# A change to a kernel

A Trainium2 kernel in raw Bass. Each change is traced through the code before it is run; then its result is given, and at the end why.

## The kernel

This version passes the check below. Parts that the changes do not touch are left out, as marked.

~~~python
from contextlib import ExitStack
import concourse.bass as bass
from concourse import mybir
ALU = mybir.AluOpType
ACT = mybir.ActivationFunctionType
AX = mybir.AxisListType
F32 = mybir.dt.float32
F32R = mybir.dt.float32r
U32 = mybir.dt.uint32
I32 = mybir.dt.int32
P = 128
BANK = 512
LN_EPS = 1e-5
def kernel_body(nc, x, ctx_t, wq, bq_t, wk, bk_t, wv, bv_t, wo, bo, router_w, router_b,
                                w1, b1_t, w2, b2, out):
    B, NQ, D = x.shape
    DC, NK = ctx_t.shape[1:]
    T = B * NQ
    TT = T // P
    KD = D // P
    KC = DC // P
    HEADS, HD = 16, D // 16
# ... lines 23 to 26 left out
    E, _, HID = w1.shape
# ... lines 28 to 34 left out
    KEYS_EVEN = [n + n % 2 for n in KEYS]
# ... lines 36 to 48 left out
    HG = HID // (4 * P)
    HT = HID // P
    TOP_K = 2
    BLOCK = 2 * P
    BT = BLOCK // P
    assert T <= 2 * BLOCK
    MAX_BLOCKS = (TOP_K * T + (E - 1) * (BLOCK - 1)) // BLOCK + 1
    TABLE = MAX_BLOCKS + 1
# ... lines 57 to 60 left out
    with ExitStack() as stack:
        def sb(name, shape, dt, where=stack):
            return where.enter_context(nc.sbuf_tensor(name, shape, dt))
        def sem(name):
            return stack.enter_context(nc.semaphore(name))
        ps = stack.enter_context(nc.psum_tensor("ps", [P, 8, BANK], F32))
        SCORE_BANK, PROJ_BANK, PV_BANK = 0, 4, 7
        ident = sb("ident", [P, P], F32)
# ... lines 69 to 133 left out
        w_raw = [None, place("w_raw1", [P, 2, 4, BANK], F32, moe)]
        w_hi = [place("w_hi0", [P, 2, 4, BANK], F32R, moe)]
        w_lo = [place("w_lo0", [P, 2, 4, BANK], F32R, moe)]
        h_f32 = place("h_f32", [P, 2 * BLOCK], F32, moe)
        h_hi = place("h_hi", [P, 2 * BLOCK], F32R, moe)
# ... lines 139 to 151 left out
        sel_t = place("sel_t", [P, BT, T], F32R, moe)
        xg_hi = place("xg_hi", [P, KD, BLOCK], F32R, moe)
        xg_lo = place("xg_lo", [P, KD, BLOCK], F32R, moe)
        h_pre = place("h_pre", [P, BANK], F32, moe)
        pad_to(LOW, "moe_pad", moe)
        acc = place("acc", [P, TT, D], F32, moe)
        w_raw[0] = place("w_raw0", [P, 2, 4, BANK], F32, moe)
# ... lines 159 to 167 left out
        y_hi = place("y_hi", [P, BT, D], F32R, moe)
        y_lo = place("y_lo", [P, BT, D], F32R, moe)
# ... lines 170 to 176 left out
        before = place("before", [P, P], F32, moe)
        slot_no = place("slot_no", [P, BLOCK], F32, moe)
        b1_cur = sb("b1_cur", [P, 1, HT], F32, moe)
# ... lines 180 to 202 left out
        rank_e = sb("rank_e", [P, E, TT], F32, moe)
# ... lines 204 to 211 left out
        base = sb("base", [P, TABLE], F32, moe)
        table_f = sb("table_f", [P, TABLE + 1], F32, moe)
        table = sb("table", [P, TABLE + 1], I32, moe)
# ... lines 215 to 220 left out
        x_loaded, wq_loaded, bias_loaded, wkv_loaded = sem("x_loaded"), sem("wq_loaded"), sem("bias_loaded"), sem("wkv_loaded")
        ctx_loaded = [sem(f"ctx_loaded{i}") for i in range(2)]
        q_loaded, wo_loaded = sem("q_loaded"), sem("wo_loaded")
        x1_loaded, bo_loaded, small_loaded = sem("x1_loaded"), sem("bo_loaded"), sem("small_loaded")
        w1_loaded = [sem(f"w1_loaded{i}") for i in range(2)]
        w2_loaded = [sem(f"w2_loaded{i}") for i in range(2)]
        out_stored = sem("out_stored")
        q_stored = sem("q_stored")
        zeroed, ident_ready, psum_zeroed = sem("zeroed"), sem("ident_ready"), sem("psum_zeroed")
        wq_high, wq_split, wkv_high, wkv_split = sem("wq_high"), sem("wq_split"), sem("wkv_high"), sem("wkv_split")
        q_ready, q_done = sem("q_ready"), sem("q_done")
        var_ready, sd_ready, xn_ready = sem("var_ready"), sem("sd_ready"), sem("xn_ready")
        xt_ready, xt_high, xt_split = sem("xt_ready"), sem("xt_high"), sem("xt_split")
        vector_step = sem("vector_step")
        qbd_high, qbd_ready = sem("qbd_high"), sem("qbd_ready")
        ctx_high, ctx_split = sem("ctx_high"), sem("ctx_split")
        proj_ready, proj_high, proj_split = sem("proj_ready"), sem("proj_high"), sem("proj_split")
        scores_ready, part_max, negmax_ready = sem("scores_ready"), sem("part_max"), sem("negmax_ready")
        exp_done, total_ready, rinv_ready, diag_ready = sem("exp_done"), sem("total_ready"), sem("rinv_ready"), sem("diag_ready")
        pv_added, pv_pieces, rows_taken = sem("pv_added"), sem("pv_pieces"), sem("rows_taken")
        pt_ready, pt_high, pt_split = sem("pt_ready"), sem("pt_high"), sem("pt_split")
        pv_ready, pv_taken = sem("pv_ready"), sem("pv_taken")
        wo_high, wo_split, ot_high, ot_split = sem("wo_high"), sem("wo_split"), sem("ot_high"), sem("ot_split")
        x1_product = sem("x1_product")
        rw_high, rw_split, numbers_ready = sem("rw_high"), sem("rw_split"), sem("numbers_ready")
        logits_product, negtop_ready, eg_ready = sem("logits_product"), sem("negtop_ready"), sem("eg_ready")
        logits_t_ready, logits_turned, counts_taken = sem("logits_t_ready"), sem("logits_turned"), sem("counts_taken")
        gates_ready, gates_turned, gates_t_ready = sem("gates_ready"), sem("gates_turned"), sem("gates_t_ready")
        b2_product = sem("b2_product")
# ... lines 250 to 256 stand in the diff
        y_ready, y_high, y_split, scatter_ready = sem("y_ready"), sem("y_high"), sem("y_split"), sem("scatter_ready")
        y_taken = sem("y_taken")
        def job_no(b, s):
            return CHUNKS + STEPS * b + s
        KEY_UNITS = [0, 1]
        def unit_no(b, s, k):
            return HALF_UNITS + BATCH_UNITS * b + HALF_UNITS * (s // CHUNKS) + UNIT0[s % CHUNKS] + k
        def key_units_done(b, g):
# ... lines 265 to 272 stand in the diff
        EARLY = 3
        def units_of(s):
            half, c = (1 - s // CHUNKS) if s >= 0 else 0, s % CHUNKS
            units = [("values", TILE0[c] + i, half) for i in range(CHUNK_TILES[c])]
            for i in range(2):
                units.insert(KEY_UNITS[i], ("keys", 2 * half + i, c))
            return units
        def first_queries(quad, copy):
            to = (quad + 2 * copy) % HPG
            return (slice(HD * quad, HD * (quad + 1)), slice(HD * to, HD * (to + 1)), slice(quad // 2, STEPS, 2),
                    slice(NQ * (quad % 2), NQ * (quad % 2 + 1)))
        def x1_bank(t):
            return PROJ_BANK + t if t < TILES_BEFORE else t - TILES_BEFORE
        def h_cols(c):
# ... lines 287 to 292 stand in the diff
            return pe.matmul(acc_ap, a_lo, b_hi, start=False, stop=stop)
        block = stack.enter_context(nc.Block())
        @block.sync
        def _(sp):
            def load_ctx(b, c, slot):
                n = KEYS[c]
                sp.dma_start(ctx_raw[slot][:, :, 0:n],
                             ctx_view[b, :, :, KEY0[c]:KEY0[c] + n] if isinstance(b, int) else
                             ctx_view[bass.ds(b, 1), :, :, KEY0[c]:KEY0[c] + n].rearrange("o p c n -> (o p) c n")
                             ).then_inc(ctx_loaded[slot], 16)
            def load_queries(b):
                for half in range(2):
                    sp.dma_start(q_both[half * HALF:(half + 1) * HALF],
                                 q_dram.rearrange("(s p) t -> p s t", p=HALF)[:, :, bass.ds(b * NQ, NQ)]
# ... lines 307 to 350 left out
            def load_w1(e, g, slot):
                cols = slice(g * BANK, (g + 1) * BANK)
                src = w1_view[e, :, :, cols] if isinstance(e, int) else \
                    w1_view[bass.ds(e, 1), :, :, cols].rearrange("o p k h -> (o p) k h")
                sp.dma_start(w_raw[slot][:, 0], src).then_inc(w1_loaded[slot], 16)
            def load_w2(e, g, slot):
                src = w2_view[e, g] if isinstance(e, int) else \
                    w2_view[bass.ds(e, 1), g].rearrange("o p j d -> (o p) j d")
                sp.dma_start(w_raw[slot][:, 1], src).then_inc(w2_loaded[slot], 16)
# ... lines 360 to 363 left out
            load_w2(0, 1, 1)
            sp.wait_ge(table_ready, 1)
            blocks = sp.value_load(table[0:1, TABLE:TABLE + 1], min_val=1, max_val=MAX_BLOCKS)
            with sp.Fori(0, blocks) as b:
                expert = sp.value_load(table[0:1, bass.ds(b, 1)], min_val=0, max_val=E - 1)
# ... lines 369 to 377 stand in the diff
                sp.wait_ge(w2_loaded[i], 16 * (HG // 2 * blocks + 1))
            sp.wait_ge(y_taken, TT * (blocks + 1))
            sp.dma_start(out_rows, acc[:]).then_inc(out_stored, 16)
            sp.wait_ge(out_stored, 16)
        @block.gpsimd
        def _(pool):
            nc.gpsimd.memset(ident[:], 0.0).then_inc(zeroed, 1)
# ... lines 385 to 390 left out
            nc.gpsimd.affine_select(out=ident[:], in_=ident[:], compare_op=ALU.not_equal, fill=1.0, base=0,
                                    pattern=[[-1, P]], channel_multiplier=1).then_inc(ident_ready, 1)
            def split_ctx(job_plus_1, c, loaded, free=None):
                slot, n = c % 2, KEYS_EVEN[c]
                pool.wait_ge(ctx_loaded[slot], loaded)
                if free is not None:
                    pool.wait_ge(proj_ready, free)
                nc.gpsimd.tensor_tensor(ctx_hi[slot][:, :, 0:n], ctx_raw[slot][:, :, 0:n],
                                        no_query[:].rearrange("p (o i) -> p o i", o=1).broadcast_to([P, KC, n]),
                                        ALU.add).then_inc(ctx_high, 1)
                pool.wait_ge(ctx_high, job_plus_1)
                nc.gpsimd.tensor_tensor(ctx_lo[slot][:, :, 0:n], ctx_raw[slot][:, :, 0:n],
                                        ctx_hi[slot][:, :, 0:n].bitcast(F32), ALU.subtract).then_inc(ctx_split, 1)
            def place_queries(b, g):
                for half in range(2):
                    for quad in range(HPG):
                        rows, cols = slice(HD * quad, HD * (quad + 1)), slice(NQ * (quad % 2), NQ * (quad % 2 + 1))
# ... lines 408 to 436 left out
            with pool.Fori(0, B - 1) as b:
# ... lines 438 to 441 left out
            nc.gpsimd.iota(expert_no[:], pattern=[[1, E]], base=0, channel_multiplier=0,
# ... lines 443 to 445 left out
            nc.gpsimd.tensor_tensor(rw_lo[:], rw_raw[:], rw_hi[:].bitcast(F32), ALU.subtract).then_inc(rw_split, 1)
            nc.gpsimd.iota(slot_no[:], pattern=[[1, BLOCK]], base=0, channel_multiplier=0,
                           allow_small_or_imprecise_dtypes=True).then_inc(numbers_ready, 1)
            nc.gpsimd.iota(block_no[:], pattern=[[1, TABLE]], base=0, channel_multiplier=0,
# ... lines 450 to 471 stand in the diff
                nc.scalar.activation(warmed[:, i:i + 1], ones[:, 0:1], fn)
            act.wait_ge(zeroed, 6)
            warm(ACT.Sqrt, 0)
            act.wait_ge(wq_loaded, 16)
            nc.scalar.copy(wq_hi[:], wq_raw[:]).then_inc(wq_high, 1)
# ... lines 477 to 479 left out
            for k in range(KD):
                act.wait_ge(xt_ready, k + 1)
                nc.scalar.copy(xt0_hi[:, k, :], ps[:, k, :]).then_inc(xt_high, 1)
            def proj_high_part(unit, n, bank):
                kind, a, c = unit
                act.wait_ge(proj_ready, n + 1)
                if kind == "keys":
                    m = KEYS_EVEN[c]
                    for i in range(2):
                        rows = slice(i * HALF, (i + 1) * HALF)
                        last = nc.scalar.activation(k_mix[rows, 2 * a + i, KEY0[c]:KEY0[c] + m], ps[rows, bank, 0:m],
                                                    ACT.Identity, bias=bk_sb[rows, a:a + 1])
                    last.then_inc(proj_high, 1)
                else:
                    r, w, pairs = rows_of(a), D // 2, slice(c * STEPS // 2, (c + 1) * STEPS // 2)
                    nc.scalar.copy(v_mix[0:r, a, pairs, 0, :], ps[0:r, bank, 0:w].rearrange("p (s c) -> p s c", c=HALF)
# ... lines 496 to 503 left out
            nc.scalar.copy(wk_hi[:], wkv_raw[:, 0]).then_inc(wkv_high, 1)
            nc.scalar.copy(wv_hi[:], wkv_raw[:, 1]).then_inc(wkv_high, 1)
            act.wait_ge(bias_loaded, 48)
            for c in range(CHUNKS):
                job_high(None, c, range(UNITS[c]))
                if c == 0:
# ... lines 510 to 512 left out
                    for copy in range(2):
                        for quad in range(HPG):
                            src, to, pairs, cols = first_queries(quad, copy)
                            last = nc.scalar.copy(qbd_hi[to, pairs, cols], q_out[src, :, 0:NQ])
                    last.then_inc(qbd_high, GROUPS)
            def take_rows(b, s):
                act.wait_ge(pv_pieces, STEPS * b + s + 1)
                nc.scalar.copy(rinv_rows[:], ps[:, PV_BANK, 2 * P:3 * P]).then_inc(rows_taken, 1)
            def context_high(cols):
                for g in range(GROUPS):
                    nc.scalar.activation(ot_hi[:, g, cols], ot_raw[:, g, cols], ACT.Identity,
                                         bias=bv_sb[:, g:g + 1]).then_inc(ot_high, 1)
            def step(b, s, before, last=False):
                act.wait_ge(negmax_ready, STEPS * b + s + 1)
                w = KEY0[FULL]
                nc.scalar.activation(probs[:, 0:w].rearrange("p (c k) -> p c k", c=FULL),
                                     ps[:, SCORE_BANK:SCORE_BANK + FULL, 0:KEYS[0]], ACT.Exp,
                                     bias=negmax[:, 0:1], accum_out=rowsum[:, 0:1]).then_inc(exp_done, 1)
                nc.scalar.activation(probs[:, w:NK], ps[:, SCORE_BANK + FULL, 0:KEYS[FULL]], ACT.Exp,
                                     bias=negmax[:, 0:1], accum_out=rowsum[:, 1:2]).then_inc(exp_done, 1)
                has_job = not (last and s >= CHUNKS)
                if before is not None:
# ... lines 535 to 537 left out
                for c in range(CHUNKS):
                    act.wait_ge(pt_ready, CHUNKS * (STEPS * b + s) + c + 1)
                    n = CHUNK_TILES[c]
                    nc.scalar.copy(pt_mix[:, TILE0[c]:TILE0[c] + n, 0, :],
# ... lines 542 to 545 left out
                if last and s == CHUNKS:
                    act.wait_ge(pv_taken, STEPS * (B - 1) + 1)
                    context_high(slice(0, TILES_BEFORE * P))
                if last and s == CHUNKS + 1:
                    act.wait_ge(wo_loaded, 16)
                    nc.scalar.copy(wo_hi[:], wo_raw[:]).then_inc(wo_high, 1)
            act.wait_ge(q_stored, 16)
            step(0, 0, None)
            with act.Fori(0, B - 1) as b:
                for s in range(1, STEPS):
                    step(b, s, (b, s - 1))
                step(b + 1, 0, (b, STEPS - 1))
            for s in range(1, STEPS):
                step(B - 1, s, (B - 1, s - 1), last=True)
# ... lines 560 to 573 stand in the diff
            warm(ACT.Exp, 3)
            for k in range(KD):
                act.wait_ge(xt_ready, KD + k + 1)
                nc.scalar.copy(xt_hi[:, k, :], ps[:, 4 + k, :]).then_inc(xt_high, 1)
            nc.scalar.copy(xn_hi[:], xn[:]).then_inc(xn_high, 1)
            act.wait_ge(negtop_ready, 1)
# ... lines 580 to 587 stand in the diff
                for k in range(KD):
                    act.wait_ge(gather_ready, KD * b + k + 1)
                    nc.scalar.copy(xg_hi[:, k, :], ps[:, 4 + k, 0:BLOCK]).then_inc(xg_high, 1)
            def take_sel_t(b):
                act.wait_ge(sel_turned, BT * b + 1)
                nc.scalar.copy(sel_t[:, 0, :], ps[:, 6, :]).then_inc(sel_t_taken[0], 1)
            gathered_high(0)
            act.wait_ge(wide_ready, 1)
            with act.Fori(0, blocks) as b:
                act.wait_ge(b1_set, b + 1)
                is_wide = act.value_load(wide[0:1, bass.ds(b, 1)], min_val=0, max_val=1)
                with act.If(is_wide > 0):
                    for c in range(HT):
                        act.wait_ge(h_ready, HT * b + c + 1)
                        for h in (h_f32, h_hi):
# ... lines 603 to 632 stand in the diff
                gathered_high(b + 1)
        @block.vector
        def _(dve):
            steps = [0]
            def step(ins):
                steps[0] += 1
                ins.then_inc(vector_step, 1)
                dve.wait_ge(vector_step, steps[0])
            def layernorm(src, dst, n):
# ... lines 642 to 644 left out
                nc.vector.tensor_scalar(ve[:], mv[:, :, 1], LN_EPS, None, ALU.add).then_inc(var_ready, 1)
# ... lines 646 to 648 left out
                step(nc.vector.tensor_tensor(sdn[:], sd[:], sq[:], ALU.add))
                step(nc.vector.tensor_scalar(sq[:], sdn[:], 0.5, None, ALU.mult))
                step(nc.vector.reciprocal(rstd[:], sq[:]))
                for t in range(TT):
                    nc.vector.tensor_scalar(dst[:, t, :], src[:, t, :], mv[:, t, 0:1], rstd[:, t:t + 1],
                                            ALU.subtract, ALU.mult).then_inc(xn_ready, 1)
# ... lines 655 to 661 left out
            nc.vector.tensor_tensor(wq_lo[:], wq_raw[:], wq_hi[:].bitcast(F32), ALU.subtract).then_inc(wq_split, 1)
            for k in range(KD):
                dve.wait_ge(xt_high, k + 1)
                nc.vector.tensor_tensor(xt0_lo[:, k, :], ps[:, k, :], xt0_hi[:, k, :].bitcast(F32),
                                        ALU.subtract).then_inc(xt_split, 1)
            for i, (hi, lo) in enumerate([(wk_hi, wk_lo), (wv_hi, wv_lo)]):
                dve.wait_ge(wkv_high, i + 1)
                nc.vector.tensor_tensor(lo[:], wkv_raw[:, i], hi[:].bitcast(F32), ALU.subtract).then_inc(wkv_split, 1)
            dve.wait_ge(bias_loaded, 48)
            for m in range(KD):
                dve.wait_ge(q_ready, m + 1)
                nc.vector.tensor_scalar(q_out[:, m, :], ps[:, 4 + m, :], bq_sb[:, m:m + 1], SCALE,
                                        ALU.add, ALU.mult).then_inc(q_done if m < KD - 1 else pv_taken, 1)
            def proj_low_part(unit, n, bank):
                kind, a, c = unit
                dve.wait_ge(proj_high, n + 1)
                if kind == "keys":
                    m = KEYS_EVEN[c]
                    cols = slice(KEY0[c], KEY0[c] + m)
# ... lines 681 to 687 left out
                else:
                    r, w, pairs = rows_of(a), D // 2, slice(c * STEPS // 2, (c + 1) * STEPS // 2)
                    nc.vector.tensor_tensor(v_mix[0:r, a, pairs, 1, :],
                                            ps[0:r, bank, 0:w].rearrange("p (s c) -> p s c", c=HALF),
                                            v_mix[0:r, a, pairs, 0, :].bitcast(F32), ALU.subtract).then_inc(proj_split, 1)
# ... lines 693 to 698 left out
            def take_context(b, s):
# ... lines 700 to 706 left out
                nc.vector.tensor_tensor(pv_sum[:], pv_high[:], pv_low[:], ALU.add).then_inc(pv_added, 1)
                dve.wait_ge(rows_taken, n + 1)
                dve.wait_ge(pv_added, n + 1)
                for h in range(2):
                    rows, cols = slice(HD * h, HD * (h + 1)), slice(NQ * h, NQ * (h + 1))
# ... lines 712 to 716 left out
            for c in range(CHUNKS):
                job_low(None, c, range(UNITS[c]))
                if c == 0:
                    dve.wait_ge(qbd_high, GROUPS)
                    for copy in range(2):
                        for quad in range(HPG):
                            src, to, pairs, cols = first_queries(quad, copy)
# ... lines 724 to 726 left out
            def context_low(cols, done):
                for g in range(GROUPS):
                    dve.wait_ge(ot_high, done + g + 1)
                    nc.vector.scalar_tensor_tensor(out=ot_lo[:, g, cols], in0=ot_raw[:, g, cols], scalar=bv_sb[:, g:g + 1],
                                                   in1=ot_hi[:, g, cols].bitcast(F32), op0=ALU.add,
                                                   op1=ALU.subtract).then_inc(ot_split, 1)
# ... lines 733 to 737 left out
            def softmax(b, s, before, last=False):
# ... lines 739 to 751 left out
                nc.vector.tensor_reduce(total[:], rowsum[:], AX.X, ALU.add).then_inc(total_ready, 1)
                for c in range(CHUNKS):
                    dve.wait_ge(pt_high, CHUNKS * n + c + 1)
                    m = CHUNK_TILES[c]
                    nc.vector.tensor_tensor(pt_mix[:, TILE0[c]:TILE0[c] + m, 1, :],
                                            ps[:, SCORE_BANK + c, 0:m * P].rearrange("p (t r) -> p t r", t=m),
                                            pt_mix[:, TILE0[c]:TILE0[c] + m, 0, :].bitcast(F32),
                                            ALU.subtract).then_inc(pt_split, 1)
# ... lines 760 to 762 left out
                    if c == 1:
                        dve.wait_ge(rinv_ready, n + 1)
                        nc.vector.tensor_scalar(rinv_diag[:], ident[:], rinv[:, 0:1], None,
# ... lines 766 to 768 left out
                if last and s == CHUNKS:
                    context_low(slice(0, TILES_BEFORE * P), 0)
                if last and s == CHUNKS + 1:
                    dve.wait_ge(wo_high, 1)
                    nc.vector.tensor_tensor(wo_lo[:], wo_raw[:], wo_hi[:].bitcast(F32), ALU.subtract
                                            ).then_inc(wo_split, 1)
                if last and s == CHUNKS + 2:
                    dve.wait_ge(x1_loaded, 16)
                    dve.wait_ge(bo_loaded, 16)
                    for t in range(TT):
                        step(nc.vector.tensor_tensor(acc[:, t, :], acc[:, t, :], bo_bc[:], ALU.add))
# ... lines 780 to 783 left out
            with dve.Fori(0, B - 1) as b:
                for s in range(1, STEPS):
                    softmax(b, s, (b, s - 1))
                softmax(b + 1, 0, (b, STEPS - 1))
            for s in range(1, STEPS):
                softmax(B - 1, s, (B - 1, s - 1), last=True)
            take_context(B - 1, STEPS - 1)
            context_low(slice(TILES_BEFORE * P, T), GROUPS)
# ... lines 792 to 808 stand in the diff
            nc.vector.tensor_copy(logits_t[:], ps[0:E, 0, :]).then_inc(logits_t_ready, 1)
            dve.wait_ge(logits_turned, 1)
            for t in range(TT):
                last = nc.vector.tensor_tensor(logits[:, t, :], ps[:, 1, t * E:(t + 1) * E], rb_bc[:], ALU.add)
            step(last)
# ... lines 814 to 824 left out
            for t in range(TT):
                last = nc.vector.scalar_tensor_tensor(out=keep[:, t, :], in0=expert_no[:], scalar=top_atf[:, t, 1:2],
                                                      in1=is_first[:, t, :], op0=ALU.is_equal, op1=ALU.add)
# ... lines 828 to 830 left out
            step(nc.vector.tensor_reduce(gsum[:], egk[:], AX.X, ALU.add))
# ... lines 832 to 849 left out
            def select(b, ranks, first_rank):
                nc.vector.tensor_scalar(key_cur[:], ranks, first_rank, None, ALU.subtract).then_inc(key_set, 1)
                dve.wait_ge(key_set, b + 1)
                for t in range(TT):
                    last = nc.vector.tensor_scalar(sel[:, t, :], slot_no[:], key_cur[:, 0, t:t + 1], None, ALU.is_equal)
                last.then_inc(sel_ready, 1)
# ... lines 856 to 865 left out
            step(nc.vector.scalar_tensor_tensor(out=sums[0][:, PAD:], in0=count, scalar=float(BLOCK), in1=some[:],
                                                op0=ALU.is_gt, op1=ALU.add))
            for i in range(3):
                d = 1 << i
                step(nc.vector.tensor_tensor(sums[i + 1][:, PAD:], sums[i][:, PAD:], sums[i][:, PAD - d:PAD - d + E],
                                             ALU.add))
            blocks_to = sums[3][:, PAD:].rearrange("p (o e) -> p o e", o=1).broadcast_to([P, TABLE, E])
            blocks_of = sums[0][:, PAD:].rearrange("p (o e) -> p o e", o=1).broadcast_to([P, TABLE, E])
            numbers = block_no[:].rearrange("p (b o) -> p b o", o=1).broadcast_to([P, TABLE, E])
            step(nc.vector.tensor_tensor(past[:], blocks_to, numbers, ALU.is_le))
            nc.vector.tensor_tensor(past_n[:], past[:], blocks_of, ALU.mult)
            step(nc.vector.tensor_reduce(owner[:], past[:], AX.X, ALU.add))
            nc.vector.tensor_scalar(table_f[:, 0:TABLE], owner[:], float(E - 1), None, ALU.min)
            step(nc.vector.tensor_copy(table_f[:, TABLE:TABLE + 1], sums[3][:, PAD + E - 1:PAD + E]))
            nc.vector.tensor_copy(table[:], table_f[:]).then_inc(table_ready, 1)
            step(nc.vector.tensor_reduce(start[:], past_n[:], AX.X, ALU.add))
            step(nc.vector.tensor_tensor(start2[:], block_no[:], start[:], ALU.subtract))
            step(nc.vector.tensor_scalar(base[:], start2[:], float(BLOCK), None, ALU.mult))
            step(nc.vector.tensor_tensor(owned[:], owner[:].rearrange("p (b o) -> p b o", o=1).broadcast_to([P, TABLE, E]),
                                         expert_no[:].rearrange("p (o e) -> p o e", o=1).broadcast_to([P, TABLE, E]),
                                         ALU.is_equal))
            step(nc.vector.tensor_tensor(owned_n[:], owned[:],
                                         count.rearrange("p (o e) -> p o e", o=1).broadcast_to([P, TABLE, E]), ALU.mult))
            step(nc.vector.tensor_reduce(left[:], owned_n[:], AX.X, ALU.add))
# ... lines 890 to 917 stand in the diff
                dve.wait_ge(y_taken, TT * (b + 1))
                nc.vector.tensor_copy(gate_cur[:], gates_e[:, bass.ds(expert, 1), :]).then_inc(gate_set, 1)
                is_wide = dve.value_load(wide[0:1, bass.ds(b, 1)], min_val=0, max_val=1)
                with dve.If(is_wide > 0):
                    for c in range(HT):
                        cols = h_cols(c)
# ... lines 924 to 938 stand in the diff
                                            ALU.subtract).then_inc(y_split, 1)
                gathered_low(b + 1)
                dve.wait_ge(gate_set, b + 1)
                for t in range(TT):
                    dve.wait_ge(scatter_ready, TT * b + t + 1)
                    bank = t if t < 2 else 2 + t
                    nc.vector.scalar_tensor_tensor(out=acc[:, t, :], in0=ps[:, bank, :], scalar=gate_cur[:, 0, t:t + 1],
                                                   in1=acc[:, t, :], op0=ALU.mult, op1=ALU.add).then_inc(y_taken, 1)
        @block.tensor
        def _(pe):
            def turn(src, bank0, n):
                pe.wait_ge(xn_ready, n)
                for k in range(KD):
                    for t in range(TT):
                        last = pe.transpose(ps[:, bank0 + k, t * P:(t + 1) * P], src[:, t, k * P:(k + 1) * P], ident[:])
# ... lines 954 to 964 left out
            def project(unit, n, bank):
                kind, a, c = unit
                for k in range(KC):
                    if kind == "keys":
                        slot, m, cols = c % 2, KEYS_EVEN[c], slice(a * P, (a + 1) * P)
                        last = three_pass(pe, ps[:, bank, 0:m], wk_hi[:, k, cols], wk_lo[:, k, cols],
                                          ctx_hi[slot][:, k, 0:m], ctx_lo[slot][:, k, 0:m], k == 0, k == KC - 1)
                    else:
                        chunk = max(i for i in range(CHUNKS) if TILE0[i] <= a)
                        slot, r, w = chunk % 2, rows_of(a), D // 2
                        keys = slice((a - TILE0[chunk]) * P, (a - TILE0[chunk]) * P + r)
                        cols = slice(c * w, (c + 1) * w)
# ... lines 977 to 979 left out
            def run_job(b, s, ks):
                for k in ks:
                    local = UNIT0[s % CHUNKS] + k
                    n = unit_no(b, s, k) if b is not None else local
                    if k == 0:
                        pe.wait_ge(ctx_split, job_no(b, s) + 1 if b is not None else s + 1)
# ... lines 986 to 1011 left out
            def step(b, s, before, last_batch=False):
# ... lines 1013 to 1016 left out
                for c in range(CHUNKS):
# ... lines 1018 to 1020 left out
                    cols = slice(KEY0[c], KEY0[c] + m)
# ... lines 1022 to 1061 left out
            for t in range(TT):
                last = pe.transpose(ps[:, 1, t * E:(t + 1) * E], logits_t[:, t * P:(t + 1) * P], ident[0:E, 0:E])
# ... lines 1064 to 1069 left out
            for t in range(TT):
                last = pe.transpose(ps[0:E, 3, t * P:(t + 1) * P], gates[:, t, :], ident[:])
            last.then_inc(gates_turned, 1)
            def gather(b, ks=range(KD)):
                pe.wait_ge(sel_ready, b + 1)
# ... lines 1075 to 1079 left out
                    last.then_inc(gather_ready, 1)
            def hidden(b, c):
                g, i = c // 4, c % 4
                if c >= 2:
                    pe.wait_ge(h_split, HT * b + c - 1)
# ... lines 1085 to 1091 stand in the diff
                                      xg_hi[:, k, :], xg_lo[:, k, :], k == 0, k == KD - 1)
# ... lines 1093 to 1099 stand in the diff
                for t in range(tiles):
                    first = c % 2 * BLOCK + t * P if tiles == BT else i * P
                    rows = slice(first, first + P)
                    last = three_pass(pe, ps[:, t, :], h_hi[:, rows], h_lo[:, rows],
# ... lines 1104 to 1111 stand in the diff
                    if t == 0:
                        pe.wait_ge(y_split, BT * (b + 1))
                    if t == 2:
                        pe.wait_ge(xg_low, KD * (b + 1) + 2)
                    rows = slice(t * P, (t + 1) * P)
                    for u in range(tiles):
                        pe.matmul(ps[:, bank, :], sel_t[:, u, rows], y_hi[:, u, :], start=(u == 0), stop=False)
                        last = pe.matmul(ps[:, bank, :], sel_t[:, u, rows], y_lo[:, u, :], start=False,
# ... lines 1120 to 1127 left out
            pe.wait_ge(table_ready, 1)
            blocks = pe.value_load(table[0:1, TABLE:TABLE + 1], min_val=1, max_val=MAX_BLOCKS)
            pe.wait_ge(y_taken, TT)
            pe.wait_ge(wide_ready, 1)
            def turn_sel(b):
                for u in range(BT):
                    for t in range(TT):
                        last = pe.transpose(ps[:, 6 + u, t * P:(t + 1) * P], sel[:, t, u * P:(u + 1) * P].bitcast(F32),
                                            ident[:])
                    last.then_inc(sel_turned, 1)
            def gather_next(b, ks):
                for i in range(BT):
                    pe.wait_ge(sel_t_taken[i], b + 1)
                gather(b + 1, ks)
            def wide_block(b):
                hidden(b, 0)
                turn_sel(b)
                for c in range(1, HT):
                    hidden(b, c)
                    outputs(b, c - 1, BT)
                outputs(b, HT - 1, BT)
                gather_next(b, range(KD))
                scatter(b, BT)
            def hidden_group(b, g):
# ... lines 1152 to 1158 stand in the diff
                                      w_lo[g % 2][:, 0, k, :], k == 0, k == KD - 1)
                last.then_inc(h_ready, 2)
            def turn_hidden(b, g):
                pe.wait_ge(h_high, HT * b + 4 * g + 2)
                for i in range(4):
                    cols = slice(i * P, (i + 1) * P)
                    last = pe.transpose(ps[:, 3, cols], h_pre[:, cols], ident[:])
                last.then_inc(h_ready, 2)
            def narrow_block(b):
                hidden_group(b, 0)
                turn_sel(b)
                turn_hidden(b, 0)
                for g in range(1, HG):
                    hidden_group(b, g)
                    for i in range(4):
# ... lines 1174 to 1176 left out
                for i in range(4):
                    outputs(b, 4 * (HG - 1) + i, 1)
                gather_next(b, range(KD - 1, KD))
                scatter(b, 1)
            with pe.Fori(0, blocks) as b:
                is_wide = pe.value_load(wide[0:1, bass.ds(b, 1)], min_val=0, max_val=1)
# ... lines 1183 to 1218 left out
~~~

## The check

Each version is built for the chip and then run in the instruction-level simulator with its race detector on. The run must end, and the outputs must be finite and agree with the reference within bounds. A version can fail by a data race, a semaphore race, a deadlock, NaN or inf, wrong values, a read of memory that it has not written, or a refusal by the build. The simulator fills memory that was never written with NaN and refuses most reads of bytes that still belong to an earlier tile.

## Change 1, to the kernel above

~~~diff
--- before.py
+++ after.py
@@ -250,7 +250,7 @@
         counts_product, table_ready, xn_high, xn_split = sem("counts_product"), sem("table_ready"), sem("xn_high"), sem("xn_split")
         wide_ready = sem("wide_ready")
         w1_high, w1_split, w2_high, w2_split = sem("w1_high"), sem("w1_split"), sem("w2_high"), sem("w2_split")
-        w_used, b1_set, gate_set, key_set, sel_ready = sem("w_used"), sem("b1_set"), sem("gate_set"), sem("key_set"), sem("sel_ready")
+        h_relu, b1_set, gate_set, key_set, sel_ready = sem("h_relu"), sem("b1_set"), sem("gate_set"), sem("key_set"), sem("sel_ready")
         sel_turned, sel_t_taken = sem("sel_turned"), [sem(f"sel_t_taken{i}") for i in range(BT)]
         gather_ready, xg_high, xg_low = sem("gather_ready"), sem("xg_high"), sem("xg_low")
         h_ready, h_high, h_split = sem("h_ready"), sem("h_high"), sem("h_split")
@@ -265,8 +265,8 @@
             return BATCH_UNITS * b + HALF_UNITS * (g // 2) + UNIT0[CHUNKS - 1] + KEY_UNITS[g % 2] + 1
         def value_units_done(b, s):
             return BATCH_UNITS * b + HALF_UNITS * (s // CHUNKS + 1)
-        AHEAD = 8
-        NEXT_FREE = 5
+        PIECES = 2
+        PIECE = 4 // PIECES
         LAST_UNITS = BATCH_UNITS * B
         TILES_BEFORE = 3
         assert TILES_BEFORE * P <= (B - 1) * NQ and TT == TILES_BEFORE + 1
@@ -287,6 +287,10 @@
             return slice(c % 2 * BLOCK, (c % 2 + 1) * BLOCK)
         def rows_of(t):
             return P if t < KT - 1 else KLAST
+        def pieces_done(b, group, piece):
+            return PIECES * (HG * b + group) + piece + 1
+        def piece_of(piece):
+            return slice(PIECE * piece, PIECE * (piece + 1))
         def three_pass(pe, acc_ap, a_hi, a_lo, b_hi, b_lo, start, stop):
             pe.matmul(acc_ap, a_hi, b_hi, start=start, stop=False)
             pe.matmul(acc_ap, a_hi, b_lo, start=False, stop=False)
@@ -369,9 +373,9 @@
                 expert_next = sp.value_load(table[0:1, bass.ds(b + 1, 1)], min_val=0, max_val=E - 1)
                 for g in range(HG):
                     owner_next = expert if g + 2 < HG else expert_next
-                    sp.wait_ge(w1_split, 4 * (HG * b + g + 1))
+                    sp.wait_ge(w1_split, pieces_done(b, g, PIECES - 1))
                     load_w1(owner_next, (g + 2) % HG, g % 2)
-                    sp.wait_ge(w2_split, 4 * (HG * b + g + 1))
+                    sp.wait_ge(w2_split, pieces_done(b, g, PIECES - 1))
                     load_w2(owner_next, (g + 2) % HG, g % 2)
             for i in range(2):
                 sp.wait_ge(w1_loaded[i], 16 * (HG // 2 * blocks + 1))
@@ -450,22 +454,8 @@
                            allow_small_or_imprecise_dtypes=True).then_inc(numbers_ready, 1)
             nc.gpsimd.affine_select(out=before[:], in_=ones[:], compare_op=ALU.is_gt, fill=0.0, base=0,
                                     pattern=[[1, P]], channel_multiplier=-1).then_inc(numbers_ready, 1)
-            def split_w1(part_no, j):
-                slot, i = j // 4 % 2, j % 4
-                pool.wait_ge(w1_high, part_no + 1)
-                nc.gpsimd.tensor_tensor(w_lo[slot][:, 0, i, :], w_raw[slot][:, 0, i, :],
-                                        w_hi[slot][:, 0, i, :].bitcast(F32), ALU.subtract).then_inc(w1_split, 1)
-            for j in range(4):
-                split_w1(j, j)
             pool.wait_ge(xn_high, 1)
             nc.gpsimd.tensor_tensor(xn_lo[:], xn[:], xn_hi[:].bitcast(F32), ALU.subtract).then_inc(xn_split, 1)
-            for j in range(4, AHEAD):
-                split_w1(j, j)
-            pool.wait_ge(table_ready, 1)
-            blocks = pool.value_load(table[0:1, TABLE:TABLE + 1], min_val=1, max_val=MAX_BLOCKS)
-            with pool.Fori(0, blocks) as b:
-                for c in range(HT):
-                    split_w1(HT * b + c + AHEAD, c + AHEAD)
         @block.scalar
         def _(act):
             def warm(fn, i):
@@ -560,14 +550,22 @@
             take_rows(B - 1, STEPS - 1)
             act.wait_ge(pv_taken, STEPS * B + 1)
             context_high(slice(TILES_BEFORE * P, T))
-            def split_w1_high(j, b=None):
-                slot, i = j // 4 % 2, j % 4
-                if i == 0:
-                    n = j // 8 + 1
-                    act.wait_ge(w1_loaded[slot], 16 * (HG // 2 * b + n if b is not None else n))
-                nc.scalar.copy(w_hi[slot][:, 0, i, :], w_raw[slot][:, 0, i, :]).then_inc(w1_high, 1)
-            for j in range(4):
-                split_w1_high(j)
+            def w1_high_piece(group, piece, b=0):
+                slot = group % 2
+                if piece == 0:
+                    act.wait_ge(w1_loaded[slot], 16 * (HG // 2 * b + group // 2 + 1))
+                nc.scalar.copy(w_hi[slot][:, 0, piece_of(piece), :], w_raw[slot][:, 0, piece_of(piece), :]
+                               ).then_inc(w1_high, 1)
+            def w2_high_piece(group, piece, b=0):
+                slot = group % 2
+                if piece == 0:
+                    act.wait_ge(w2_loaded[slot], 16 * (HG // 2 * b + group // 2 + 1))
+                nc.scalar.copy(w_hi[slot][:, 1, piece_of(piece), :], w_raw[slot][:, 1, piece_of(piece), :]
+                               ).then_inc(w2_high, 1)
+            for piece in range(PIECES):
+                w1_high_piece(0, piece)
+            for piece in range(PIECES):
+                w2_high_piece(0, piece)
             warm(ACT.Sqrt, 2)
             act.wait_ge(var_ready, 2)
             nc.scalar.activation(sd[:], ve[:], ACT.Sqrt).then_inc(sd_ready, 1)
@@ -580,8 +578,8 @@
             for t in range(TT):
                 last = nc.scalar.activation(eg[:, t, :], logits[:, t, :], ACT.Exp, bias=negtop[:, t:t + 1])
             last.then_inc(eg_ready, 1)
-            for j in range(4, AHEAD):
-                split_w1_high(j)
+            for piece in range(PIECES):
+                w1_high_piece(1, piece)
             act.wait_ge(table_ready, 1)
             blocks = act.value_load(table[0:1, TABLE:TABLE + 1], min_val=1, max_val=MAX_BLOCKS)
             def gathered_high(b):
@@ -603,30 +601,35 @@
                             last = nc.scalar.activation(h[:, h_cols(c)], ps[:, 2 + c % 2, 0:BLOCK], ACT.Relu,
                                                         bias=b1_cur[:, 0, c:c + 1])
                         last.then_inc(h_high, 1)
-                        if c + NEXT_FREE >= AHEAD:
-                            split_w1_high(c + NEXT_FREE, b)
+                        g = c // 4
+                        if c % 4 == 0 and g > 0:
+                            w1_high_piece(g + 1, 1, b)
+                        elif c % 4 == 1:
+                            w2_high_piece(g + 1, 0, b)
+                        elif c % 4 == 2:
+                            w2_high_piece(g + 1, 1, b)
+                        elif c % 4 == 3:
+                            w1_high_piece(g + 2, 0, b)
                         if c == 0:
                             take_sel_t(b)
+                    w1_high_piece(HG + 1, 1, b)
                 with act.Else():
                     for g in range(HG):
                         done = HT * b + 4 * g
                         act.wait_ge(h_ready, done + 2)
                         nc.scalar.copy(h_pre[:], ps[:, 2, :]).then_inc(h_high, 2)
-                        for i in range(3):
-                            if 4 * g + i + NEXT_FREE >= AHEAD:
-                                split_w1_high(4 * g + i + NEXT_FREE, b)
+                        for piece in range(PIECES):
+                            w1_high_piece(g + 2, piece, b)
                         if g == 0:
                             take_sel_t(b)
                         act.wait_ge(h_ready, done + 4)
-                        for h in (h_f32, h_hi):
-                            for i in range(4):
-                                cols = slice(i * P, (i + 1) * P)
-                                last = nc.scalar.activation(h[:, cols], ps[:, 3, cols], ACT.Relu,
-                                                            bias=b1_cur[:, 0, 4 * g + i:4 * g + i + 1])
+                        for i in range(4):
+                            cols = slice(i * P, (i + 1) * P)
+                            last = nc.scalar.activation(h_hi[:, cols], ps[:, 3, cols], ACT.Relu,
+                                                        bias=b1_cur[:, 0, 4 * g + i:4 * g + i + 1])
                         last.then_inc(h_high, 2)
-                        split_w1_high(4 * g + 3 + NEXT_FREE, b)
-                for j in range(HT + NEXT_FREE, HT + AHEAD):
-                    split_w1_high(j, b)
+                        for piece in range(PIECES):
+                            w2_high_piece(g + 1, piece, b)
                 for t in range(BT):
                     act.wait_ge(y_ready, BT * b + t + 1)
                     nc.scalar.copy(y_hi[:, t, :], ps[:, t, :]).then_inc(y_high, 1)
@@ -792,17 +795,24 @@
             for t in range(TILES_BEFORE - 1, TT):
                 add_product(t, t + 1)
             layernorm(acc, xn, 2)
-            dve.wait_ge(w2_loaded[0], 16)
-            for i in range(4):
-                nc.vector.tensor_copy(w_hi[0][:, 1, i, :], w_raw[0][:, 1, i, :]).then_inc(w2_high, 1)
+            def w1_low_piece(group, piece, b=0):
+                slot = group % 2
+                dve.wait_ge(w1_high, pieces_done(b, group, piece))
+                nc.vector.tensor_tensor(w_lo[slot][:, 0, piece_of(piece), :], w_raw[slot][:, 0, piece_of(piece), :],
+                                        w_hi[slot][:, 0, piece_of(piece), :].bitcast(F32),
+                                        ALU.subtract).then_inc(w1_split, 1)
+            def w2_low_piece(group, piece, b=0):
+                slot = group % 2
+                dve.wait_ge(w2_high, pieces_done(b, group, piece))
+                nc.vector.tensor_tensor(w_lo[slot][:, 1, piece_of(piece), :], w_raw[slot][:, 1, piece_of(piece), :],
+                                        w_hi[slot][:, 1, piece_of(piece), :].bitcast(F32),
+                                        ALU.subtract).then_inc(w2_split, 1)
+            w1_low_piece(0, 0)
             for k in range(KD):
                 dve.wait_ge(xt_high, KD + k + 1)
                 nc.vector.tensor_tensor(xt_lo[:, k, :], ps[:, 4 + k, :], xt_hi[:, k, :].bitcast(F32),
                                         ALU.subtract).then_inc(xt_split, 1)
-            for i in range(4):
-                dve.wait_ge(w2_high, i + 1)
-                nc.vector.tensor_tensor(w_lo[0][:, 1, i, :], w_raw[0][:, 1, i, :], w_hi[0][:, 1, i, :].bitcast(F32),
-                                        ALU.subtract).then_inc(w2_split, 1)
+            w1_low_piece(0, 1)
             dve.wait_ge(small_loaded, 64)
             dve.wait_ge(numbers_ready, 1)
             dve.wait_ge(logits_product, 1)
@@ -890,28 +900,21 @@
             step(nc.vector.tensor_tensor(left2[:], left[:], base[:], ALU.subtract))
             nc.vector.tensor_scalar(wide[:], left2[:], float(P), None, ALU.is_gt).then_inc(wide_ready, 1)
             gathered_low(0)
+            for piece in range(PIECES):
+                w2_low_piece(0, piece)
             for t in range(TT):
                 dve.wait_ge(b2_product, t + 1)
                 nc.vector.tensor_tensor(acc[:, t, :], ps[:, t, :], acc[:, t, :], ALU.add).then_inc(y_taken, 1)
             dve.wait_ge(table_ready, 1)
             blocks = dve.value_load(table[0:1, TABLE:TABLE + 1], min_val=1, max_val=MAX_BLOCKS)
-            def split_w2(b, c):
-                g, i = c // 4, c % 4
-                slot = (g + 1) % 2
-                if i == 0:
-                    dve.wait_ge(w2_loaded[slot], 16 * (HG // 2 * b + (g + 1) // 2 + 1))
-                    if g > 0:
-                        dve.wait_ge(w_used, (HG - 1) * b + g)
-                nc.vector.tensor_copy(w_hi[slot][:, 1, i, :], w_raw[slot][:, 1, i, :]).then_inc(w2_high, 1)
-                if c == 1:
-                    dve.wait_ge(sel_turned, BT * b + 2)
-                    nc.vector.tensor_copy(sel_t[:, 1, :], ps[:, 7, :]).then_inc(sel_t_taken[1], 1)
-                if c == HT // 2:
-                    expert_next = dve.value_load(table[0:1, bass.ds(b + 1, 1)], min_val=0, max_val=E - 1)
-                    select(b + 1, rank_e[:, bass.ds(expert_next, 1), :], base[:, bass.ds(b + 1, 1)])
-                dve.wait_ge(w2_high, 4 * (HG * b + g + 1) + i + 1)
-                nc.vector.tensor_tensor(w_lo[slot][:, 1, i, :], w_raw[slot][:, 1, i, :],
-                                        w_hi[slot][:, 1, i, :].bitcast(F32), ALU.subtract).then_inc(w2_split, 1)
+            for piece in range(PIECES):
+                w1_low_piece(1, piece)
+            def take_sel_t(b):
+                dve.wait_ge(sel_turned, BT * b + 2)
+                nc.vector.tensor_copy(sel_t[:, 1, :], ps[:, 7, :]).then_inc(sel_t_taken[1], 1)
+            def select_next(b):
+                expert_next = dve.value_load(table[0:1, bass.ds(b + 1, 1)], min_val=0, max_val=E - 1)
+                select(b + 1, rank_e[:, bass.ds(expert_next, 1), :], base[:, bass.ds(b + 1, 1)])
             with dve.Fori(0, blocks) as b:
                 expert = dve.value_load(table[0:1, bass.ds(b, 1)], min_val=0, max_val=E - 1)
                 nc.vector.tensor_copy(b1_cur[:], b1_sb[:, bass.ds(expert, 1), :]).then_inc(b1_set, 1)
@@ -924,15 +927,44 @@
                         dve.wait_ge(h_high, HT * b + c + 1)
                         nc.vector.tensor_tensor(h_lo[:, cols], h_f32[:, cols], h_hi[:, cols].bitcast(F32),
                                                 ALU.subtract).then_inc(h_split, 1)
-                        split_w2(b, c)
+                        g = (c - 1) // 4
+                        if c % 4 == 1 and g > 0:
+                            w1_low_piece(g + 1, 1, b)
+                        elif c % 4 == 2:
+                            w2_low_piece(g + 1, 0, b)
+                        elif c % 4 == 3:
+                            w2_low_piece(g + 1, 1, b)
+                        elif c % 4 == 0 and c > 0:
+                            w1_low_piece(g + 2, 0, b)
+                        if c == 1:
+                            take_sel_t(b)
+                        if c == HT // 2:
+                            select_next(b)
+                    w1_low_piece(HG + 1, 0, b)
+                    w1_low_piece(HG + 1, 1, b)
+                    dve.sem_inc(h_relu, HG)
                 with dve.Else():
                     for g in range(HG):
-                        for i in range(2):
-                            split_w2(b, 4 * g + i)
+                        if g > 0:
+                            for piece in range(PIECES):
+                                w2_low_piece(g, piece, b)
+                        if g == 0:
+                            take_sel_t(b)
+                        if g == 2:
+                            select_next(b)
+                        dve.wait_ge(h_ready, HT * b + 4 * g + 4)
+                        for i in range(4):
+                            cols = slice(i * P, (i + 1) * P)
+                            last = nc.vector.tensor_scalar(h_f32[:, cols], ps[:, 3, cols], b1_cur[:, 0, 4 * g + i:4 * g + i + 1],
+                                                           0.0, ALU.add, ALU.max)
+                        last.then_inc(h_relu, 1)
                         dve.wait_ge(h_high, HT * b + 4 * g + 4)
+                        dve.wait_ge(h_relu, HG * b + g + 1)
                         nc.vector.tensor_tensor(h_lo[:], h_f32[:], h_hi[:].bitcast(F32), ALU.subtract).then_inc(h_split, 4)
-                        for i in range(2, 4):
-                            split_w2(b, 4 * g + i)
+                        for piece in range(PIECES):
+                            w1_low_piece(g + 2, piece, b)
+                    for piece in range(PIECES):
+                        w2_low_piece(HG, piece, b)
                 for t in range(BT):
                     dve.wait_ge(y_high, BT * b + t + 1)
                     nc.vector.tensor_tensor(y_lo[:, t, :], ps[:, t, :], y_hi[:, t, :].bitcast(F32),
@@ -1085,7 +1117,7 @@
                 cols = slice(i * P, (i + 1) * P)
                 for k in range(KD):
                     if i == 0:
-                        pe.wait_ge(w1_split, 4 * (HG * b + g) + k + 1)
+                        pe.wait_ge(w1_split, pieces_done(b, g, k // PIECE))
                     if c == 0:
                         pe.wait_ge(xg_low, KD * b + k + 1)
                     last = three_pass(pe, ps[:, 2 + c % 2, 0:BLOCK], w_hi[g % 2][:, 0, k, cols], w_lo[g % 2][:, 0, k, cols],
@@ -1093,7 +1125,7 @@
                 last.then_inc(h_ready, 1)
             def outputs(b, c, tiles):
                 g, i = c // 4, c % 4
-                pe.wait_ge(w2_split, 4 * (HG * b + g) + i + 1)
+                pe.wait_ge(w2_split, pieces_done(b, g, i // PIECE))
                 pe.wait_ge(h_split, HT * b + c + 1)
                 if c == 0:
                     pe.wait_ge(y_taken, TT * (b + 1))
@@ -1104,8 +1136,6 @@
                                       w_hi[g % 2][:, 1, i, :], w_lo[g % 2][:, 1, i, :], c == 0, c == HT - 1)
                     if c == HT - 1:
                         last.then_inc(y_ready, 1 if t < tiles - 1 else BT - t)
-                if i == 3 and c < HT - 1:
-                    last.then_inc(w_used, 1)
             def scatter(b, tiles):
                 for t in range(TT):
                     bank = t if t < 2 else 2 + t
@@ -1152,7 +1182,7 @@
                 if g > 0:
                     pe.wait_ge(h_high, HT * b + 4 * g - 2)
                 for k in range(KD):
-                    pe.wait_ge(w1_split, 4 * (HG * b + g) + k + 1)
+                    pe.wait_ge(w1_split, pieces_done(b, g, k // PIECE))
                     if g == 0:
                         pe.wait_ge(xg_low, KD * b + k + 1)
                     last = three_pass(pe, ps[:, 2, :], xg_hi[:, k, 0:P], xg_lo[:, k, 0:P], w_hi[g % 2][:, 0, k, :],
~~~

### Trace

1. The hunks, in order.
- Semaphore line: `w_used` leaves, `h_relu` comes; the count is unchanged.
- `AHEAD`, `NEXT_FREE` become `PIECES = 2`, `PIECE = 2`; helpers `pieces_done`, `piece_of`.
- SP: release waits for w1/w2 loads recounted.
- Pool: `split_w1` and its loop leave; `xn_lo` stays.
- ACT prologue: w1 high of group 0, w2 high of group 0, later w1 high of group 1.
- ACT loop: wide and narrow schedules of `w_hi`; narrow no longer writes `h_f32`.
- DVE prologue: `w1_low_piece`, `w2_low_piece` into `w_lo`.
- DVE loop: schedules; narrow `h_f32` now comes from PSUM bank 3, counted by `h_relu`; wide adds `dve.sem_inc(h_relu, HG)`.
- PE: waits recounted; `w_used` increments leave.

2. Are the piece counts consistent? HG = 4 and HT = 16 are taken for the trips (HID is not printed). `pieces_done(b,g,p)` is 2(4b+g)+p+1. ACT w1: groups 0, 1 before the loop, then in a wide block c=3 gives (2,0), c=4 (2,1), c=7 (3,0), c=8 (3,1), c=11 (4,0), c=12 (4,1), c=15 (5,0), and the tail (5,1). That is eight per block, in order. ACT w2: group 0 first, then c=1,2 group 1, c=5,6 group 2, c=9,10 group 3, c=13,14 group 4. Narrow g gives w1(g+2) and w2(g+1), the same totals.

3. DVE wide uses `g = (c - 1) // 4`. c=2,3: w2(1). c=4: w1(2,0). c=5: w1(2,1). c=6,7: w2(2). c=8,9: w1(3). c=12,13: w1(4). c=14,15: w2(4). Tail: both pieces of w1(5). At c=1, g=0 and nothing is issued. DVE narrow: w2(g) for g=1..3, w1(g+2), then w2(4). Every low piece follows its high piece, and both branches issue the same pieces per block, so branches may alternate freely between blocks.

4. Do the loads close in a cycle? SP order is w1(2), w2(2), w1(3), w2(3), w1(4) and so on. `w1_loaded` for group 2 asks 16*(0+1+1)=32, the second load of slot 0; group 5 asks 48, the third of slot 1. In narrow, ACT g=2 needs w1(4), which stands behind w2(3), which needs w2_split 4. DVE reaches that at the start of g=1, after ACT's w2(1) at the end of g=0. ACT g=3 needs w1(5), behind w2(4), which needs w2_split of group 2, done at the start of DVE g=2. In wide, w1(4) is needed at c=11 and w1_split of group 2 is finished at c=5. PE `outputs` of group 3 needs w2(3), done at DVE c=10,11 or at narrow g=3 start. No cycle shows.

5. With `w_used` gone, what protects `w_hi[slot][:, 1]`? Wide w2(g+1,0) is written at c=4g+1, after `h_ready` for `hidden(4g+1)`. PE issues `hidden(4g)`, `outputs(4g-1)`, `hidden(4g+1)`. The Trainium skill's TensorE page states that matmuls start and end in program order, so group g-1 has been consumed. Closed. In narrow the write follows `h_ready` done+4 of `turn_hidden(g)`. Whether all `outputs` of group g-1 precede it lies in lines 1174 to 1176, left out; the ACT write of `h_hi`, read by those outputs, hangs on the same wait, so both need that order.

6. Is `w_hi[slot][:, 0]` overwritten too early? w1(g+2) starts after `hidden(4g+3)` in wide, or after `hidden_group(g)` in narrow. PE had waited for that group's `w1_split`, so the DVE read of the old high part is done as well. `w_lo` follows `w1_high` or `w2_high`. Ordered.

7. Prologue: `w_hi[0][:, 1]` is now written by ACT before the second layernorm, formerly by DVE after it. `place` puts it over earlier bytes, and which tiles those are is left out. It lies between `w_hi0[:, 0]` and `w_lo0[:, 0]` if placement is consecutive, and those were already written this early. SP's load order (lines 360 to 363) is also left out; only a load of w2 group 0 waiting on the layernorm could block ACT before `sd`. No fault is shown; both remain open risks.

8. `b1_cur` is now read by DVE, which wrote it itself; the skill warns that same-engine read-after-write needs a wait. DVE waits `h_ready` HT*b+4; `turn_hidden(0)` waits `h_high` HT*b+2; ACT makes that after `act.wait_ge(b1_set, b + 1)`. The chain covers the write. The `tensor_scalar` has one PSUM tensor, an fp32 [P,1] scalar and an immediate: legal, the form `q_out` already uses.

9. `h_relu`: block b, narrow, increments one per g and waits HG*b+g+1; a wide block adds HG on the DVE itself. No earlier `h_relu` increment is pending there, since each narrow one was waited for. The subtract thus sees `h_f32` written. Rewriting `h_f32` at g+1 waits `h_ready` of `turn_hidden(g+1)`, behind outputs that awaited `h_split`. The same outputs keep PE from overwriting bank 3 before DVE has read it. These close.

10. Who touches bank 3 at one time? After `turn_hidden(b, g)` adds 2, ACT passes `act.wait_ge(h_ready, done + 4)` and reads `ps[:, 3, cols]` for `h_hi`. DVE passes `dve.wait_ge(h_ready, HT * b + 4 * g + 4)`, the same value, and reads `ps[:, 3, cols]` for `h_f32`. Is either ordered after the other? DVE waits `h_high` HT*b+4g+4 only after its four reads. ACT never waits `h_relu`. Between `h_ready` and ACT's reads stands only `done + 4`. Nothing orders them.

11. Both are reads, so no byte is overwritten. The skill's PSUM page counts this case nevertheless: VectorE and ScalarE on one bank and quadrant collide, read against read included, with colliding readers getting wrong data. Both instructions span all 128 partitions. The deleted form had ACT read bank 3 for both `h_f32` and `h_hi`, with DVE reading only SBUF. The printed `xt0`, projection and `y` paths put a semaphore between the ACT read and the DVE read of a bank.

12. Could timing always part them? Before the wait DVE at g=0 does only `take_sel_t`, and at g>0 the w2 pieces; ACT does two w1 pieces. Both may be waiting when PE finishes, so overlap is open in every narrow block. Wide blocks have only ACT reading banks 2 and 3. ACT reads bank 6 and DVE bank 7 for `sel_t`, which are distinct.

13. Weighing: counts, loads, buffer reuse and `h_relu` hold where printed. The one fault found is the unordered ACT and DVE access to PSUM bank 3 in the narrow branch, a bank conflict. The doubt is whether the detector reports two reads. The forecast is a data race of the bank-conflict kind; the hidden placement of `w_hi[0][:, 1]` would fall in the same class.

Verdict before the run: it fails with a data race (chance of passing: 37 in 100).

### Result

The version failed with a data race.

~~~text
PsumBankConflict: PSUM bank conflict (core 0): Activation READ(ps) and the earlier DVE READ(ps) both use PSUM bank 3, partitions 0-31, and nothing orders them: the earlier instruction is DVE instruction #1720 and engine Activation is only synchronized with DVE instructions through #1714.
Prior Instruction I-3082 : DVE TensorScalarPtr out=[dt.float32@h_f32_set+384:[[512, 128], [1, 128]]] in=[dt.float32@ps_set+1920:[[4096, 128], [1, 128]], dt.float32@b1_cur_set+3:[[16, 128], [1, 1]], 0] op0=AluOpType.add reverse0=False op1=AluOpType.max reverse1=False apply_transpose=False is_tensor_scalar_addr=False is_scalar_tensor_tensor=False is_tensor_tensor_scan=False negate_second_output=False  update:S[h_relu]++1
Current Instruction I-1405 : ACT Activation wait:S[h_ready]>=R[Activation_tmp_1402] out=[dt.float32r@h_hi_set:[[512, 128], [1, 128]]] in=[dt.float32@ps_set+1536:[[4096, 128], [1, 128]], dt.float32@b1_cur_set:[[16, 128], [1, 1]], 1, 0] func=ActivationFunctionType.Relu 
~~~

## Trying a fix

Step 10 found this fault. The Current line is ACT's first `h_hi` read, `ps_set+1536`; the Prior line, DVE #1720, is the fourth `h_f32` read, `ps_set+1920`, with `b1_cur_set+3`. ACT is ordered only through #1714. The existing `h_high` wait, moved ahead of the DVE reads, supplies the order.

~~~diff
--- before.py
+++ after.py
@@ -954,4 +954,5 @@
                             select_next(b)
                         dve.wait_ge(h_ready, HT * b + 4 * g + 4)
+                        dve.wait_ge(h_high, HT * b + 4 * g + 4)
                         for i in range(4):
                             cols = slice(i * P, (i + 1) * P)
@@ -959,5 +960,4 @@
                                                            0.0, ALU.add, ALU.max)
                         last.then_inc(h_relu, 1)
-                        dve.wait_ge(h_high, HT * b + 4 * g + 4)
                         dve.wait_ge(h_relu, HG * b + g + 1)
                         nc.vector.tensor_tensor(h_lo[:], h_f32[:], h_hi[:].bitcast(F32), ALU.subtract).then_inc(h_split, 4)
~~~

ACT adds its last 2 to `h_high` after all four bank 3 reads, so DVE now reads afterwards. Those ACT reads wait for no `h_relu`, so no cycle forms; no count changes. `h_split` still follows the DVE reads and holds back the PE outputs. The remaining risk is a hidden second fault: the reuse of `w_hi[slot][:, 1]` and of bank 3 rests on the left-out PE lines 1174 to 1176. That leaves a pass likely. Chance of passing: 84 in 100.

The patched version passed the check.

The pass confirms that, with the `h_high` wait ahead of the DVE reads, ACT and DVE are ordered on bank 3 in the check; the patched version was not run on a chip. This cures the fault. It gives up the overlap of the two engines' reads of bank 3. The `h_ready` wait kept in front is implied by the `h_high` wait. The reuse order that rests on lines 1174 to 1176 stays unread.

## Why change 1 failed

The deciding rule: ScalarE and VectorE reads of one PSUM bank and quadrant with nothing ordering them are a bank conflict; by the Trainium skill's PSUM page, colliding readers mostly get wrong data. Different columns do not help. Before the change, ACT made both reads in its own order and DVE subtracted from SBUF. By that page a chip is harmed when the reads overlap in time; the failing version was not run on one.

The trace in hindsight. Steps 10 and 11 decided it, and the cause named is the reported one.

Step 12, "DVE at g=0 does only `take_sel_t`", holds only inside the narrow branch: the `b1_cur` and `gate_cur` copies come before it in the block. "at g>0 the w2 pieces" omits `select_next` at g=2, and "ACT does two w1 pieces" omits ACT's own `take_sel_t` at g=0. The overlap conclusion stands.

Step 9's "These close" rested on the left-out body of the narrow loop, an order that step 5 had left open. Step 7 rested on hidden placement. Step 2's HT = 16 was assumed, and the message's `b1_cur` row of 16 confirms it.

The result settles the doubt in step 13: two reads are reported. The patched version passes the check with the early `w_hi[0][:, 1]` write of step 7 untouched, so that write raised no fault there.

To carry over. When a change gives a second engine an access to a PSUM bank, check that something orders it against every access by another engine to that bank and 32-partition quadrant, since read against read also collides. Two engines released by the same semaphore value are one way for that order to be missing.
